# A change to a kernel

A Trainium2 kernel in Tile for eight cores. Each change is traced through the code before it is run; then its result is given, and at the end why.

## The inputs

From the reference program:

~~~python
kernel_name = 'mk_adaln_d1_jaxref_r4_3fd88b'
_drawn_inputs = setup_float32
def setup_float32(seed: int=0):
    np.random.seed(seed)
    _w = jnp.asarray
    def _L0_attn_setup():
        import jax, jax.numpy as jnp
        import numpy as np
        D_MODEL = 256
        NHEAD = 16
        D_K = D_MODEL // NHEAD
        MAX_REL = 256
        key = jax.random.key(0)
        ks = jax.random.split(key, 6)
        B, S = (4, 512)
        s = 1.0 / np.sqrt(D_MODEL)
        x = jax.random.normal(ks[0], (B, S, D_MODEL), dtype=jnp.float32)
        W_qkv = jax.random.normal(ks[1], (D_MODEL, 3 * D_MODEL), dtype=jnp.float32) * s
        b_qkv = jnp.zeros((3 * D_MODEL,), dtype=jnp.float32)
        W_out = jax.random.normal(ks[2], (D_MODEL, D_MODEL), dtype=jnp.float32) * s
        b_out = jnp.zeros((D_MODEL,), dtype=jnp.float32)
        rel_bias = jax.random.normal(ks[3], (2 * MAX_REL + 1, NHEAD), dtype=jnp.float32) * 0.02
        return {'x': x, 'W_qkv': W_qkv, 'b_qkv': b_qkv, 'W_out': W_out, 'b_out': b_out, 'rel_bias': rel_bias}
    _L0_attn_in = _L0_attn_setup()
    def _L0_ffn_setup():
        import jax, jax.numpy as jnp
        import numpy as np
        B, S, H, E, K, I = (4, 512, 256, 8, 2, 1024)
        GATE_EPS = 1e-06
        LN_EPS = 1e-05
        key = jax.random.key(0)
        k0, k1, k2, k3 = jax.random.split(key, 4)
        x = jax.random.normal(k0, (B, S, H), jnp.float32)
        gate_w = jax.random.normal(k1, (E, H), jnp.float32) * np.float32(np.sqrt(2.0 / (H + E)))
        expert_bias = jnp.zeros((E,), jnp.float32)
        w_up = jax.random.normal(k2, (E, I, H), jnp.float32) * np.float32(np.sqrt(2.0 / (H + I)))
        w_down = jax.random.normal(k3, (E, H, I), jnp.float32) * np.float32(np.sqrt(2.0 / (H + I)))
        return {'x': x, 'gate_w': gate_w, 'expert_bias': expert_bias, 'w_up': w_up, 'w_down': w_down}
    _L0_ffn_in = _L0_ffn_setup()
    _L0_c = _w((lambda *s: np.random.randn(*s).astype(np.float32) * 0.05)(8, 256))
    _L0_wmod = _w((lambda *s: np.random.randn(*s).astype(np.float32) * 0.05)(256, 6 * 256) * 256 ** (-0.5))
    _d = {'L0_attn_x': _L0_attn_in['x'], 'L0_attn_W_qkv': _L0_attn_in['W_qkv'], 'L0_attn_b_qkv': _L0_attn_in['b_qkv'], 'L0_attn_W_out': _L0_attn_in['W_out'], 'L0_attn_b_out': _L0_attn_in['b_out'], 'L0_attn_rel_bias': _L0_attn_in['rel_bias'], 'L0_ffn_gate_w': _L0_ffn_in['gate_w'], 'L0_ffn_expert_bias': _L0_ffn_in['expert_bias'], 'L0_ffn_w_up': _L0_ffn_in['w_up'], 'L0_ffn_w_down': _L0_ffn_in['w_down'], 'L0_c': _L0_c, 'L0_wmod': _L0_wmod}
    _x0 = _d['L0_attn_x']
    _d['L0_attn_x'] = jax.random.normal(jax.random.fold_in(jax.random.key(0), 1), (8, 512, 256), dtype=_x0.dtype)
    del _x0
    return _d
def setup_float32(seed=0):
    import zlib
    import numpy as np
    out = dict(_drawn_inputs(seed))
    spreads = {'L0_attn_b_qkv': (0.0, 0.1), 'L0_attn_b_out': (0.0, 0.1), 'L0_ffn_expert_bias': (0.0, 0.1)}
    factors = {'L0_attn_rel_bias': 62.397}
    for name, (base, spread) in spreads.items():
        noise = np.random.default_rng([zlib.crc32(name.encode()), seed]).standard_normal(out[name].shape)
        drawn = base * np.exp(spread * noise) if base else spread * noise
        out[name] = jnp.asarray(drawn.astype(out[name].dtype))
    for name, factor in factors.items():
        out[name] = (out[name] * factor).astype(out[name].dtype)
    return out
def setup_inputs():
    return {k: jnp.asarray(v).astype(jnp.bfloat16) for k, v in setup_float32(0).items()}
~~~

## The kernel

This version passes the check below. Parts that the changes do not touch are left out, as marked.

~~~python
import concourse.bass as bass
import concourse.tile as tile
from concourse import mybir
from concourse.masks import make_identity
from concourse.libnrt import PhysicalAddress, logical_to_physical_core_id
from concourse.replica_groups import get_dma_mask_from_physical
from contextlib import ExitStack
BF = mybir.dt.bfloat16
F16 = mybir.dt.float16
F32 = mybir.dt.float32
I32 = mybir.dt.int32
U32 = mybir.dt.uint32
ALU = mybir.AluOpType
ACT = mybir.ActivationFunctionType
AX = mybir.AxisListType
EN = mybir.EngineType
def input_shard_spec():
    m = ("core_a", "core_b", "hbm")
    return {"L0_attn_x": (m, None, None), "L0_c": (m, None)}
def kernel(tc, ins, outs):
    nc = tc.nc
    x_d = ins["L0_attn_x"]
    out = outs[0]
    S, D, H = 512, 256, 16
    V, G, A, P = nc.vector, nc.gpsimd, nc.scalar, nc.tensor
    with (
        tc.sbuf_pool(name="const", bufs=1) as cp,
        tc.sbuf_pool(name="work", bufs=1) as wp,
        tc.tile_pool(name="dram", bufs=1, space=bass.MemoryType.DRAM) as dp,
    ):
# ... lines 31 to 33 left out
        es2.enter_context(tc.manual_schedule(engines={EN.PE, EN.Activation, EN.DVE, EN.Pool, EN.SP}))
        rel_sb = cp.tile([128, 4, H], BF, name="rel_sb")
        x_sb = wp.tile([128, 4, D], BF, name="x_sb")
        cvec = cp.tile([128, 2], BF, name="cvec")
        wmod = cp.tile([128, 2, 1536], BF, name="wmod")
        rel_last = cp.tile([1, H], BF, name="rel_last")
        wqkv = cp.tile([128, 2, 768], BF, name="wqkv")
        bqkv = cp.tile([1, 768], BF, name="bqkv")
# ... lines 42 to 50 left out
        ident = cp.tile([128, 128], BF, name="ident")
        make_identity(nc, ident[:])
        ones = cp.tile([128, 512], BF, name="ones")
        V.memset(ones[:], 1.0)
        wqk = cp.tile([128, 2, 2, H, 32], BF, name="wqk")
        V.memset(wqk[:], 0.0)
        bqk = cp.tile([1, 2, H, 32], BF, name="bqk")
        V.memset(bqk[:], 0.0)
        epst = cp.tile([128, 1], F32, name="epst")
        V.memset(epst[:], 1e-5)
        v_sb = ap.tile([128, 4, H, 17], BF, name="v_sb")
        G.memset(v_sb[:, :, :, 16:17], 1.0)
        tri = cp.tile([128, 128], BF, name="tri")
        G.affine_select(out=tri[:], in_=ones[:, 0:128], pattern=[[1, 128]], compare_op=ALU.is_ge, fill=0.0, base=0, channel_multiplier=-1)
        bout = cp.tile([1, D], BF, name="bout")
        G.dma_start(out=bout[:], in_=ins["L0_attn_b_out"].rearrange("(o n) -> o n", o=1))
        ebias = cp.tile([8, 1], BF, name="ebias")
        G.dma_start(out=ebias[:], in_=ins["L0_ffn_expert_bias"].rearrange("(n o) -> n o", o=1))
        gate_n = cp.tile([8, D], BF, name="gate_n")
        G.dma_start(out=gate_n[:], in_=ins["L0_ffn_gate_w"][:, :])
        wout = cp.tile([128, 2, D], BF, name="wout")
        G.dma_start(out=wout[:], in_=ins["L0_attn_W_out"].rearrange("(t p) n -> p t n", p=128))
        io512 = cp.tile([128, 512], F16, name="io512")
        G.iota(io512[:], pattern=[[1, 512]], base=1, channel_multiplier=0, allow_small_or_imprecise_dtypes=True)
        io8 = cp.tile([128, 8], F32, name="io8")
        G.iota(io8[:], pattern=[[1, 8]], base=0, channel_multiplier=0, allow_small_or_imprecise_dtypes=True)
        identf = cp.tile([8, 8], F32, name="identf")
        onesf = cp.tile([8, 128], F32, name="onesf")
        G.memset(onesf[:], 1.0)
        rec = wp.tile([128, 4, 2, 2], F32, name="rec")
        for k in range(2):
            G.iota(rec[:, :, k, 0:1], pattern=[[128, 4], [1, 1]], base=1, channel_multiplier=1, allow_small_or_imprecise_dtypes=True)
        zrow = cp.tile([128, 16], F32, name="zrow")
        G.memset(zrow[:], 0.0)
        rec_d = [dp.tile([1024, 2], F32, name=f"rec_d{k}") for k in range(8)]
        ext_d = dp.tile([2, H, 1024], BF, name="ext_d")
        ext = cp.tile([H, 2, 1024], BF, name="ext")
        toep = ap.tile([128, H, 896], BF, name="toep")
        modr = cp.tile([128, 4, D], F32, name="modr")
        hT = ap.tile([128, 2, S], BF, name="hT")
        hTr = ap.tile([128, 2, S], BF, name="hTr")
        qk = ap.tile([128, 2, 4, S], BF, name="qk")
        bcol = cp.tile([128, 8], F32, name="bcol")
        xT = ap.tile([128, 2, S], BF, name="xT")
        o_nat = ap.tile([128, 4, D], BF, name="o_nat")
        oT = ap.tile([128, 2, S], BF, name="oT")
        psp = es.enter_context(tc.psum_pool(name="psS", bufs=3))
        psa = es.enter_context(tc.psum_pool(name="psA", bufs=2))
        def big(shape, dt=F32, name="big"):
            return psp.tile(shape, dt, name=name, tag="s")
        def small(shape, dt=F32, name="small"):
            return psa.tile(shape, dt, name=name, tag="a")
        pwm = small([128, 512], name="pwm")
        def warm(n):
            for _ in range(n):
                P.matmul(pwm[:], lhsT=ones[:, 0:128], rhs=ones[:], start=True, stop=True)
        warm(5)
        pe_ = big([H, 2, 512], name="pe_")
        peA, peB = pe_[:, 0, :], pe_[:, 1, :]
        pev = peA.rearrange("h (p t) -> h p t", t=4)
        P.matmul(peB[:, 0:255], lhsT=rel_sb[0:1, 0, :], rhs=ones[0:1, 0:255], start=True, stop=True)
        P.matmul(peB[:, 255:512], lhsT=rel_last[:], rhs=ones[0:1, 0:257], start=True, stop=True)
        for t in range(4):
            P.matmul(pev[:, :, t], lhsT=rel_sb[:, t, :], rhs=ident[:], start=True, stop=True)
        sc = cp.tile([128, 2], F32, name="sc")
        sch = cp.tile([128, 2], BF, name="sch")
        scl = cp.tile([128, 2], BF, name="scl")
# ... lines 118 to 120 left out
        def load_toep(h0, which=None):
            which = (0 if h0 < 4 else (h0 % 4) // 2) if which is None else which
            src = bass.AP(tensor=ext_d.tensor, offset=ext_d[which, h0:h0 + 1, 0:1].offset, ap=[[1, 128], [1024, 2], [1, 896]])
            nc.sync.dma_start(out=toep[:, h0:h0 + 2, :], in_=src)
        def rstd(mv, name):
            ln = wp.tile([128, 4], F32, name=name + "_ln")
            rs = wp.tile([128, 4], F32, name=name + "_rs")
            A.activation(ln[:], mv[:, :, 1], ACT.Ln, bias=epst[:])
            A.activation(rs[:], ln[:], ACT.Exp, scale=-0.5)
            return rs
        st1 = wp.tile([128, 4, 6], F32, name="st1")
        mv1 = wp.tile([128, 4, 2], F32, name="mv1")
# ... lines 133 to 137 left out
        A.activation(ext[:, 0, 255:767], peA, ACT.Exp)
        nc.sync.dma_start(out=ext_d[0], in_=ext[:, 0, :])
        nmr1 = wp.tile([128, 4], F32, name="nmr1")
        xn = ap.tile([128, 4, D], BF, name="xn")
        V.tensor_scalar(out=sc[:], in0=sc[:], scalar1=1.0, scalar2=None, op0=ALU.add)
        V.reciprocal(sc[:], sc[:])
        V.tensor_tensor(out=sc[:], in0=sc[:], in1=cvec[:], op=ALU.mult)
        V.tensor_copy(sch[:], sc[:])
        V.tensor_tensor(out=scl[:], in0=sc[:], in1=sch[:], op=ALU.subtract)
        V.scalar_tensor_tensor(out=nmr1[:], in0=mv1[:, :, 0], scalar=-1.0, in1=rs1[:], op0=ALU.mult, op1=ALU.mult)
# ... lines 148 to 151 left out
        modc = cp.tile([128, 2, 2, 2], F32, name="modc")
        def mod_cols(x):
            pc = small([128, 4], name="pc")
            for i in range(4):
                k = 0
                c = 6 * x + i
                for t in range(2):
                    for s_ in (sch, scl):
                        P.matmul(pc[:, i:i + 1], lhsT=wmod[:, t, c * 128:(c + 1) * 128], rhs=s_[:, t:t + 1], start=(k == 0), stop=(k == 3))
                        k += 1
            V.tensor_copy(modc[:, x], pc[:].rearrange("p (y z) -> p y z", y=2))
            V.tensor_scalar(out=modc[:, x, 1, :], in0=modc[:, x, 1, :], scalar1=1.0, scalar2=None, op0=ALU.add)
        warm(5)
        mod_cols(0)
        warm(2)
        load_toep(0)
        load_toep(2)
        nc.sync.dma_start(out=wmod[:, :, 512:1536], in_=wm_v[:, :, 512:1536])
        V.tensor_copy(wqk[:, :, :, :, 0:16], wqkv[:, :, 0:512].rearrange("p t (s h d) -> p t s h d", s=2, h=H))
        V.tensor_copy(bqk[:, :, :, 0:16], bqkv[:, 0:512].rearrange("p (s h d) -> p s h d", s=2, h=H))
        pT = [big([128, S], BF, name=f"pT{kh}") for kh in range(2)]
        for kh in range(2):
            for t in range(4):
# ... lines 175 to 177 left out
        for o_, i_ in ((hT[:, 0, :], pT[0][:]), (hTrv[:, 0], pTr[0])):
            V.tensor_scalar(out=o_, in0=i_, scalar1=modc[:, 0, 1, 0:1], scalar2=modc[:, 0, 0, 0:1], op0=ALU.mult, op1=ALU.add)
        for o_, i_ in ((hT[:, 1, :], pT[1][:]), (hTrv[:, 1], pTr[1])):
            A.activation(o_, i_, ACT.Identity, scale=modc[:, 0, 1, 1:2], bias=modc[:, 0, 0, 1:2])
        pb = small([128, 10])
        bqkf = bqk[:].rearrange("p s h d -> p (s h d)")
        for g in range(8):
            P.matmul(pb[:, g:g + 1], lhsT=bqkf[:, g * 128:(g + 1) * 128], rhs=ones[0:1, 0:1], start=True, stop=True)
        for c in range(2):
            P.matmul(pb[:, 8 + c:9 + c], lhsT=bqkv[:, 512 + c * 128:640 + c * 128], rhs=ones[0:1, 0:1], start=True, stop=True)
        V.tensor_copy(bcol[:], pb[:, 0:8])
        bvT = cp.tile([128, 2], BF, name="bvT")
        V.tensor_copy(bvT[:], pb[:, 8:10])
        wqkf = wqk[:].rearrange("p t s h d -> p t (s h d)")
        def qk_half(g, s):
            pq = small([128, S], name="pq")
            c0 = (s * 4 + g) * 128
            for kh in range(2):
                P.matmul(pq[:], lhsT=wqkf[:, kh, c0:c0 + 128], rhs=(hT, hTr)[s][:, kh, :], start=(kh == 0), stop=(kh == 1))
            if s == 0:
                V.tensor_scalar(out=qk[:, 0, g, :], in0=pq[:], scalar1=bcol[:, g:g + 1], scalar2=0.25, op0=ALU.add, op1=ALU.mult)
            else:
                V.tensor_scalar(out=qk[:, 1, g, :], in0=pq[:], scalar1=bcol[:, 4 + g:5 + g], scalar2=None, op0=ALU.add)
        def qk_first():
            pq = [big([128, S], name=f"pq{s_}") for s_ in range(2)]
            for s in range(2):
                c0 = s * 512
                for kh in range(2):
                    P.matmul(pq[s][:], lhsT=wqkf[:, kh, c0:c0 + 128], rhs=(hT, hTr)[s][:, kh, :], start=(kh == 0), stop=(kh == 1))
            V.tensor_scalar(out=qk[:, 0, 0, :], in0=pq[0][:], scalar1=bcol[:, 0:1], scalar2=0.25, op0=ALU.add, op1=ALU.mult)
            A.activation(qk[:, 1, 0, :], pq[1][:], ACT.Identity, bias=bcol[:, 4:5])
        def v_all():
            for i in range(2):
                pv = small([128, 2, D], name="pv")
                for a in range(2):
                    t = 2 * i + a
                    for kh in range(2):
                        P.matmul(pv[:, a, :], lhsT=hTr[:, kh, t * 128:(t + 1) * 128], rhs=wqkv[:, kh, 512:768], start=(kh == 0), stop=(kh == 1))
                V.tensor_copy(v_sb[:, 2 * i:2 * i + 2, :, 0:16], pv[:].rearrange("p t (h d) -> p t h d", h=H))
        scr = cp.tile([128, 2, 2, 128], BF, name="scr")
        sgn = cp.tile([128, 2, D], F32, name="sgn")
        mag = cp.tile([128, 2, D], F32, name="mag")
        woutg = cp.tile([128, 2, D], BF, name="woutg")
        boutg = cp.tile([128, D], BF, name="boutg")
        G.memset(boutg[:], 0.0)
        boutf = cp.tile([1, D], F32, name="boutf")
        gp = cp.tile([8, D], F32, name="gp")
        gs = cp.tile([8, D], F32, name="gs")
        gm = cp.tile([8, 4], F32, name="gm")
        gT = cp.tile([128, 2, 2, 8], BF, name="gT")
        GG = cp.tile([128, 2, 2, 8], BF, name="GG")
        woT = cp.tile([128, 2, D], BF, name="woT")
        boT = cp.tile([128, 2], BF, name="boT")
        bg = cp.tile([128, 2, 8], BF, name="bg")
        G.memset(bg[:], 0.0)
        cst = cp.tile([128, 8], F32, name="cst")
        cdg = cp.tile([8, 8], F32, name="cdg")
        gcb = cp.tile([128, D], F32, name="gcb")
        gsb = cp.tile([128, D], F32, name="gsb")
        def prep0():
            for t in range(2):
                V.tensor_scalar(out=scr[:, t, 0, :], in0=ones[:, 0:128], scalar1=sch[:, t:t + 1], scalar2=None, op0=ALU.mult)
                V.tensor_scalar(out=scr[:, t, 1, :], in0=ones[:, 0:128], scalar1=scl[:, t:t + 1], scalar2=None, op0=ALU.mult)
        def prep0b(q):
            pr = small([128, 512], name="pr")
            k = 0
            for t in range(2):
                for v in range(2):
                    P.matmul(pr[:], lhsT=scr[:, t, v, :], rhs=wmod[:, t, 512 + q * 512:1024 + q * 512], start=(k == 0), stop=(k == 3))
                    k += 1
            V.tensor_copy(modr[:, 2 * q:2 * q + 2, :].rearrange("p a d -> p (a d)"), pr[:])
        def prep1():
            for i, r in enumerate((0, 3)):
                G.tensor_scalar(out=sgn[:, i, :], in0=modr[:, r, :], scalar1=0.0, scalar2=2.0, op0=ALU.is_ge, op1=ALU.mult)
                G.tensor_scalar(out=sgn[:, i, :], in0=sgn[:, i, :], scalar1=-1.0, scalar2=None, op0=ALU.add)
                G.tensor_tensor(out=mag[:, i, :], in0=sgn[:, i, :], in1=modr[:, r, :], op=ALU.mult)
                G.tensor_scalar(out=mag[:, i, :], in0=mag[:, i, :], scalar1=0.25, scalar2=None, op0=ALU.max)
                G.tensor_tensor(out=modr[:, r, :], in0=mag[:, i, :], in1=sgn[:, i, :], op=ALU.mult)
                if i == 0:
                    for t in range(2):
                        G.tensor_tensor(out=woutg[:, t, :], in0=wout[:, t, :], in1=modr[:, 0, :], op=ALU.mult)
                    G.tensor_tensor(out=boutf[:], in0=bout[:], in1=modr[0:1, 0, :], op=ALU.mult)
                    G.tensor_scalar(out=modr[:, 2, :], in0=modr[:, 2, :], scalar1=1.0, scalar2=None, op0=ALU.add)
                    G.tensor_tensor(out=gp[:], in0=gate_n[:], in1=modr[0:8, 2, :], op=ALU.mult)
                    G.tensor_tensor(out=gs[:], in0=gate_n[:], in1=modr[0:8, 1, :], op=ALU.mult)
            G.tensor_tensor(out=gcb[:], in0=modr[:, 3, :], in1=modr[:, 2, :], op=ALU.mult)
            G.tensor_tensor(out=gsb[:], in0=modr[:, 3, :], in1=modr[:, 1, :], op=ALU.mult)
            for k in range(8):
                G.dma_start(out=rec_d[k].rearrange("(p j) c -> p (j c)", p=128), in_=zrow[:])
        def prep2():
            V.tensor_reduce(out=gm[:, 0:1], in_=gp[:], axis=AX.X, op=ALU.add)
            V.tensor_reduce(out=gm[:, 1:2], in_=gs[:], axis=AX.X, op=ALU.add)
            V.tensor_copy(identf[:], ident[0:8, 0:8])
            V.tensor_scalar(out=gm[:, 0:1], in0=gm[:, 0:1], scalar1=1.0 / D, scalar2=None, op0=ALU.mult)
            V.tensor_tensor(out=gm[:, 1:2], in0=gm[:, 1:2], in1=ebias[:], op=ALU.add)
        def prep2c():
            V.tensor_scalar(out=gp[:], in0=gp[:], scalar1=gm[:, 0:1], scalar2=None, op0=ALU.subtract)
            V.tensor_scalar(out=cdg[:], in0=identf[:], scalar1=gm[:, 1:2], scalar2=None, op0=ALU.mult)
        def prep2b():
            pg = small([128, 32])
            for t in range(2):
                P.transpose(pg[:, t * 8:t * 8 + 8], gp[:, t * 128:(t + 1) * 128], identf[:])
            P.matmul(pg[:, 16:24], lhsT=onesf[:], rhs=cdg[:], start=True, stop=True)
            pgv = pg[:, 0:16].rearrange("p (t e) -> p t e", t=2)
            V.tensor_copy(gT[:, :, 0, :], pgv)
            V.tensor_tensor(out=gT[:, :, 1, :], in0=pgv, in1=gT[:, :, 0, :], op=ALU.subtract)
            V.tensor_copy(cst[:], pg[:, 16:24])
        def prep3():
            pw = small([128, 2, D], BF)
            for hc in range(2):
                for cc in range(2):
                    P.transpose(pw[:, hc, cc * 128:(cc + 1) * 128], woutg[:, cc, hc * 128:(hc + 1) * 128], ident[:])
            V.tensor_copy(woT[:], pw[:])
        def prep3b():
            pbv = small([1, D], name="pbv")
            for cc in range(2):
                P.matmul(pbv[:], lhsT=bvT[:, cc:cc + 1], rhs=woutg[:, cc, :], start=(cc == 0), stop=(cc == 1))
            V.tensor_tensor(out=boutg[0:1, :], in0=boutf[:], in1=pbv[:], op=ALU.add)
        def prep4a():
            pg = small([128, 48])
# ... lines 298 to 303 left out
            for hc in range(2):
                P.matmul(pg[:, 40 + hc:41 + hc], lhsT=boutg[0:1, hc * 128:(hc + 1) * 128], rhs=ones[0:1, 0:1], start=True, stop=True)
            V.tensor_copy(boT[:], pg[:, 40:42])
            pgv = pg[:, 0:16].rearrange("p (t e) -> p t e", t=2)
            V.tensor_copy(GG[:, :, 0, :], pgv)
            V.tensor_tensor(out=GG[:, :, 1, :], in0=pgv, in1=GG[:, :, 0, :], op=ALU.subtract)
        def prep4b():
            pg = small([1, 8])
            k = 0
            for hc in range(2):
                for v in range(2):
                    P.matmul(pg[:], lhsT=boT[:, hc:hc + 1], rhs=gT[:, hc, v, :], start=(k == 0), stop=(k == 3))
                    k += 1
            V.tensor_copy(bg[0:1, 0, :], pg[:])
            V.tensor_tensor(out=bg[0:1, 1, :], in0=pg[:], in1=bg[0:1, 0, :], op=ALU.subtract)
        def prep5():
            px = small([128, 2, S], BF)
            for kh in range(2):
                for t in range(4):
                    P.transpose(px[:, kh, t * 128:(t + 1) * 128], x_sb[:, t, kh * 128:(kh + 1) * 128], ident[:])
            V.tensor_copy(xT[:], px[:])
        def o_transpose(c):
            po_ = small([128, S], BF)
            for t in range(4):
                P.transpose(po_[:, t * 128:(t + 1) * 128], o_nat[:, t, c * 128:(c + 1) * 128], ident[:])
            V.tensor_copy(oT[:, c, :], po_[:])
# ... lines 330 to 333 left out
        def unit(u):
            g, kt, k = u // 8, (u // 2) % 4, u % 2
            return g, kt, (k if u // 2 in (0, 15) else 1 - k)
        def plain(u):
            return u >= 8 and unit(u)[2] == 1
        def bias_mm(u, sp):
            g, kt, pr_ = unit(u)
            if plain(u):
                for a in range(2):
                    h = 4 * g + 2 + a
                    P.matmul(sp[:, a, :], lhsT=ident[:], rhs=toep[:, h, 384 - 128 * kt:896 - 128 * kt], start=True, stop=False)
        def score_mm(u, sp):
            g, kt, pr_ = unit(u)
            for a in range(2):
                hh = 2 * pr_ + a
                pl_, ph_ = 32 * hh, 32 * hh + 32
                P.matmul(sp[:, a, :], lhsT=qk[pl_:ph_, 1, g, kt * 128:(kt + 1) * 128], rhs=qk[pl_:ph_, 0, g, :], start=not plain(u), stop=True, tile_position=(pl_, 0))
        def scores(us):
            res = []
            for u in us:
                res.append(big([128, 2, S], name="sp"))
                if u in (18, 24, 26, 28, 30):
                    P.matmul(res[-1][:, 0, :], lhsT=ident[:], rhs=toep[:, 0, 0:512], start=True, stop=True)
                bias_mm(u, res[-1])
            for u, sp in zip(us, res):
                score_mm(u, sp)
            return res
        def softexp(u, sp):
            g, kt, pr_ = unit(u)
            ex = ap.tile([128, 2, S], BF, name="ex", bufs=6)
            if plain(u):
                A.activation(ex[:], sp[:], ACT.Exp)
            else:
                er = ap.tile([128, 2, S], BF, name="er", bufs=3)
                A.activation(er[:], sp[:], ACT.Exp)
                V.tensor_tensor(out=ex[:], in0=er[:], in1=toep[:, 4 * g + 2 * pr_:4 * g + 2 * pr_ + 2, 384 - 128 * kt:896 - 128 * kt], op=ALU.mult)
            return ex
        def av_step(u, ex):
# ... lines 372 to 375 left out
            for a in range(2):
                hh = 2 * pr_ + a
                for t in range(4):
                    first = u % 8 == 0 and a == 0 and t == 0
                    P.matmul(av[:, t, hh, :], lhsT=ex[:, a, t * 128:(t + 1) * 128], rhs=v_sb[:, kt, 4 * g + hh, :],
                             start=first, stop=(kt == 3), skip_group_check=True)
            if u == 31:
                plg_part()
            if u % 8 == 7:
                rc = rc_all[:, g]
                V.reciprocal(rc, av[:, :, :, 16])
                V.tensor_tensor(out=o_nat[:, :, g * 64:(g + 1) * 64].rearrange("p t (h d) -> p t h d", h=4), in0=av[:, :, :, 0:16],
                                in1=rc.rearrange("p t (h o) -> p t h o", o=1).to_broadcast([128, 4, 4, 16]), op=ALU.mult)
                if g == 2:
                    count_in(V, rc_all[:, 0:3].rearrange("p a b c -> p (a b c)"), 48, 128, 1e-30, 1e15, 2)
# ... lines 391 to 394 left out
        flag_i = wp.tile([1, 1], I32, name="flag_i")
        rc_all = ap.tile([128, 4, 4, 4], F32, name="rc_all")
        okr = ap.tile([128, 4], BF, name="okr")
        G.memset(okr[:], 0.0)
        def count_in(E, src, n, p, lo, hi, col):
            okt = ap.tile([128, 64], F32, name="okt", bufs=2)
            okp = ap.tile([128, 64], F32, name="okp", bufs=2)
            E.tensor_scalar(out=okt[0:p, 0:n], in0=src, scalar1=lo, scalar2=None, op0=ALU.is_ge)
            V.scalar_tensor_tensor(out=okp[0:p, 0:n], in0=src, scalar=hi, in1=okt[0:p, 0:n], op0=ALU.is_le, op1=ALU.mult)
            with nc.allow_low_precision("counts up to 64"):
                V.tensor_reduce(out=okr[0:p, col:col + 1], in_=okp[0:p, 0:n], axis=AX.X, op=ALU.add)
        def plg_part():
            nonlocal plg
            if plg is None:
                plg = small([128, 4, 8], name="plg")
            for t in range(4):
                for v in range(2):
                    for kh in range(2):
                        P.matmul(plg[:, t, :], lhsT=xT[:, kh, t * 128:(t + 1) * 128], rhs=gT[:, kh, v, :], start=(t == 0 and v == 0 and kh == 0), stop=False, skip_group_check=True)
                    P.matmul(plg[:, t, :], lhsT=oT[:, 0, t * 128:(t + 1) * 128], rhs=GG[:, 0, v, :], start=False, stop=False, skip_group_check=True)
                    P.matmul(plg[:, t, :], lhsT=ones[:, 0:128], rhs=bg[:, v, :], start=False, stop=False, skip_group_check=True)
        def po_part(i):
            po[i] = big([128, 2, D], name=f"po{i}")
            for a in range(2):
                t = 2 * i + a
                P.matmul(po[i][:, a, :], lhsT=ident[:], rhs=x_sb[:, t, :], start=(a == 0), stop=False, skip_group_check=True)
                P.matmul(po[i][:, a, :], lhsT=ones[:, 0:128], rhs=boutg[:], start=False, stop=False, skip_group_check=True)
                P.matmul(po[i][:, a, :], lhsT=oT[:, 0, t * 128:(t + 1) * 128], rhs=woutg[:, 0, :], start=False, stop=False, skip_group_check=True)
        qk_first()
        V.tensor_copy(ext[:, 1, 0:255], peB[:, 0:255])
        V.tensor_copy(ext[:, 1, 767:1024], peB[:, 255:512])
        V.tensor_copy(ext[:, 1, 255:767], peA)
        nc.sync.dma_start(out=ext_d[1], in_=ext[:, 1, :])
        for h0 in range(4, 16, 2):
            load_toep(h0)
        wup = wp.tile([128, 8, 2, 1024], BF, name="wup")
        wdn = wp.tile([128, 8, 8, D], BF, name="wdn")
        for e in range(8):
            nc.sync.dma_start_transpose(out=wup[:, e], in_=ins["L0_ffn_w_up"][e])
            nc.sync.dma_start_transpose(out=wdn[:, e], in_=ins["L0_ffn_w_down"][e])
        count_in(V, rel_sb[:].rearrange("p t h -> p (t h)"), 64, 128, -30.0, 30.0, 0)
        count_in(V, rel_last[:], 16, 1, -30.0, 30.0, 1)
# ... lines 437 to 454 left out
        st2 = wp.tile([128, 4, 6], F32, name="st2")
        mv2 = wp.tile([128, 4, 2], F32, name="mv2")
        ln2 = wp.tile([128, 4], F32, name="ln2")
        rs2 = wp.tile([128, 4], F32, name="rs2")
        plgs = wp.tile([128, 4, 8], F32, name="plgs")
        x1 = wp.tile([128, 4, D], F32, name="x1")
        nmr = wp.tile([128, 4], F32, name="nmr")
        lg = wp.tile([128, 4, 8], F32, name="lg")
        mx = wp.tile([128, 4, 8], F32, name="mx")
        ix = wp.tile([128, 4, 8], U32, name="ix")
        m12 = wp.tile([128, 2, 4, 8], F32, name="m12")
        M = wp.tile([128, 4, 8], BF, name="M")
        zb = wp.tile([128, 4, D], BF, name="zb")
        el = wp.tile([128, 4, 8], F32, name="el")
        cnt = wp.tile([128, 8], F32, name="cnt")
        offi = wp.tile([128, 8], F32, name="offi")
        off0 = wp.tile([128, 8], F32, name="off0")
        reg_i = wp.tile([1, 16], I32, name="reg_i")
        rk = wp.tile([128, 4, 8], F32, name="rk")
        Pm = [None] * 8
        def build_P(e):
            if Pm[e] is None:
                Pm[e] = wp.tile([128, 4, 512], BF, name="Pm", bufs=2)
            for t in range(4):
                V.tensor_scalar(out=Pm[e][:, t, :], in0=io512[:], scalar1=rk[:, t, e:e + 1], scalar2=None, op0=ALU.is_equal)
        def out_proj():
            for t in range(4):
                P.matmul(po[t // 2][:, t % 2, :], lhsT=oT[:, 1, t * 128:(t + 1) * 128], rhs=woutg[:, 1, :], start=False, stop=True, skip_group_check=True)
            for t in range(4):
                for v in range(2):
                    P.matmul(plg[:, t, :], lhsT=oT[:, 1, t * 128:(t + 1) * 128], rhs=GG[:, 1, v, :], start=False, stop=(v == 1), skip_group_check=True)
        def stats(load_flag=None):
            A.copy(x1[:, 2:4, :], po[1][:])
            for t in range(2):
                V.bn_stats(out=st2[:, t, :], in_=po[t // 2][:, t % 2, :])
            V.tensor_copy(plgs[:], plg[:])
            for t in range(2, 4):
                V.bn_stats(out=st2[:, t, :], in_=po[t // 2][:, t % 2, :])
            A.copy(x1[:, 0:2, :], po[0][:])
            for t in range(4):
                V.bn_aggr(out=mv2[:, t, :], in_=st2[:, t, :])
            if load_flag is not None:
                load_flag()
            A.activation(ln2[:], mv2[:, :, 1], ACT.Ln, bias=epst[:])
            A.activation(rs2[:], ln2[:], ACT.Exp, scale=-0.5)
        def route():
            V.scalar_tensor_tensor(out=nmr[:], in0=mv2[:, :, 0], scalar=-1.0, in1=rs2[:], op0=ALU.mult, op1=ALU.mult)
            for t in range(4):
                A.activation(zb[:, t, :], x1[:, t, :], ACT.Identity, scale=rs2[:, t:t + 1], bias=nmr[:, t:t + 1])
            rsb = rs2[:].rearrange("p (t o) -> p t o", o=1).to_broadcast([128, 4, 8])
            V.tensor_tensor(out=lg[:], in0=plgs[:], in1=rsb, op=ALU.mult)
            V.tensor_tensor(out=lg[:], in0=lg[:], in1=cst[:].rearrange("p (o e) -> p o e", o=1).to_broadcast([128, 4, 8]), op=ALU.add)
            for t in range(4):
                V.max(out=mx[:, t, :], in_=lg[:, t, :])
            for t in range(4):
                V.max_index(out=ix[:, t, :], in_max=mx[:, t, :], in_values=lg[:, t, :])
            iob = io8[:].rearrange("p (o e) -> p o e", o=1).to_broadcast([128, 4, 8])
            for k in range(2):
                V.tensor_tensor(out=m12[:, k], in0=iob, in1=ix[:, :, k:k + 1].to_broadcast([128, 4, 8]), op=ALU.is_equal)
            V.tensor_tensor(out=M[:], in0=m12[:, 0], in1=m12[:, 1], op=ALU.add)
            V.tensor_tensor(out=el[:], in0=lg[:], in1=mx[:, :, 0:1].to_broadcast([128, 4, 8]), op=ALU.subtract)
            prk = small([128, 5, 8], name="prk")
            P.matmul(prk[:, 0:4, :], lhsT=tri[:], rhs=M[:], start=True, stop=False, skip_group_check=True)
            for t in range(4):
                rb = M[:, t:t + 1, :].to_broadcast([128, 4 - t, 8])
                P.matmul(prk[:, t + 1:5, :], lhsT=ones[:, 0:128], rhs=rb, start=False, stop=(t == 3), skip_group_check=True)
            V.tensor_scalar(out=reg_i[:, 0:8], in0=prk[0:1, 4, :], scalar1=1.0, scalar2=None, op0=ALU.max)
            V.tensor_tensor(out=rk[:], in0=prk[:, 0:4, :], in1=M[:], op=ALU.mult)
            V.tensor_copy(cnt[:], prk[:, 4, :])
            build_P(0)
        def safe_attention():
            nm = ap.tile([128, 4], F32, name="nm", bufs=2)
            sm = ap.tile([128, 4], F32, name="sm", bufs=2)
            for h0 in range(0, 16, 2):
                load_toep(h0, 1)
            for h in range(H):
                g, pl_ = h // 4, 32 * (h % 4)
                fe = ap.tile([128, 4, S], BF, name="fe")
                sps_ = []
                for i in range(2):
                    sp = big([128, 2, S], name="fs")
                    for a in range(2):
                        qt = 2 * i + a
                        for kt in range(4):
                            x0 = 384 + 128 * (qt - kt)
                            P.matmul(sp[:, a, kt * 128:(kt + 1) * 128], lhsT=ident[:], rhs=toep[:, h, x0:x0 + 128], start=(kt == 0), stop=False, skip_group_check=True)
                        P.matmul(sp[:, a, :], lhsT=qk[pl_:pl_ + 32, 0, g, qt * 128:(qt + 1) * 128], rhs=qk[pl_:pl_ + 32, 1, g, :], start=False, stop=True, tile_position=(pl_, 0), skip_group_check=True)
                    V.tensor_reduce(out=nm[:, 2 * i:2 * i + 2], in_=sp[:], axis=AX.X, op=ALU.max)
                    sps_.append(sp)
                V.tensor_scalar(out=nm[:], in0=nm[:], scalar1=-1.0, scalar2=None, op0=ALU.mult)
                for qt in range(4):
                    A.activation(fe[:, qt, :], sps_[qt // 2][:, qt % 2, :], ACT.Exp, bias=nm[:, qt:qt + 1], accum_out=sm[:, qt:qt + 1])
                pt = big([128, 4, S], BF, name="ft")
                for qt in range(4):
                    for kt in range(4):
                        P.transpose(pt[:, qt, kt * 128:(kt + 1) * 128], fe[:, qt, kt * 128:(kt + 1) * 128], ident[:])
                ft = ap.tile([128, 4, S], BF, name="ftt")
                V.tensor_copy(ft[:], pt[:])
                pa = big([128, 4, 16], name="fa")
                for qt in range(4):
                    for kt in range(4):
                        P.matmul(pa[:, qt, :], lhsT=ft[:, qt, kt * 128:(kt + 1) * 128], rhs=v_sb[:, kt, h, 0:16], start=(qt == 0 and kt == 0), stop=(kt == 3), skip_group_check=True)
                V.reciprocal(sm[:], sm[:])
                V.tensor_tensor(out=o_nat[:, :, h * 16:(h + 1) * 16], in0=pa[:], in1=sm[:].rearrange("p (t o) -> p t o", o=1).to_broadcast([128, 4, 16]), op=ALU.mult)
        count_in(V, rc_all[:, 3].rearrange("p b c -> p (b c)"), 16, 128, 1e-30, 1e15, 3)
        o_transpose(1)
        pf = small([1, 4], name="pf")
        P.matmul(pf[:], lhsT=ones[:, 0:1], rhs=okr[:], start=True, stop=True)
        with nc.allow_low_precision("counts"):
            V.tensor_reduce(out=flag_i[:], in_=pf[:], axis=AX.X, op=ALU.add)
        out_proj()
        fls = []
        stats(lambda: fls.append(nc.values_load_multi_w_load_instructions(flag_i[0:1, 0:1], min_val=0, max_val=16400, skip_runtime_bounds_check_because="a count of at most 16400 entries")[1][0]))
        fl = fls[0]
        with tc.If(fl < 16400):
            safe_attention()
            o_transpose(0)
            o_transpose(1)
            po_part(0)
            po_part(1)
            plg_part()
            out_proj()
            stats()
        route()
        zs = wp.tile([128, 4], F32, name="zs")
        wsum = wp.tile([128, 4], F32, name="wsum")
        pos = wp.tile([128, 4, 8], F32, name="pos")
        pk = wp.tile([128, 2, 4, 8], F32, name="pk")
        pk2 = wp.tile([128, 2, 4, 8], F32, name="pk2")
        posf = wp.tile([128, 2, 4], F32, name="posf")
        posu = wp.tile([128, 2, 4], U32, name="posu")
        A.activation(el[:], el[:], ACT.Exp)
        A.preload_act_table_set("gelu_and_others")
        es.close()
        mp = es.enter_context(tc.sbuf_pool(name="moe", bufs=1, reuse_waits="tile"))
        psh, ash1, ash2 = [], [], []
        def load_counts(e0, e1):
            _, n = nc.values_load_multi_w_load_instructions(reg_i[0:1, e0:e1], engines=[EN.PE, EN.Activation], min_val=1, max_val=512,
                                                            skip_runtime_bounds_check_because="counts over 512 tokens")
            for e in range(e0, e1):
                psh.append(P.shape_register(e))
                P.move_shape([psh[e]], [[(1, n[e - e0])]])
                ash1.append(A.shape_register(2 * e))
                ash2.append(A.shape_register(2 * e + 1))
                A.move_shape([ash1[e], ash2[e]], [[(1, n[e - e0])], [(1, n[e - e0]), (512, 2)]])
        load_counts(0, 1)
        V.tensor_tensor_scan(out=offi[:], data0=cnt[:], data1=cnt[:], initial=0.0, op0=ALU.add, op1=ALU.bypass)
        V.tensor_tensor(out=off0[:], in0=offi[:], in1=cnt[:], op=ALU.subtract)
        V.tensor_copy(reg_i[:, 8:16], off0[0:1, :])
        build_P(1)
        _, oreg = nc.values_load_multi_w_load_instructions(reg_i[0:1, 8:16], engines=[EN.DVE], min_val=0, max_val=1024, skip_runtime_bounds_check_because="sums of counts over 1024 slots")
        V.tensor_tensor(out=pos[:], in0=rk[:], in1=off0[:].rearrange("p (o e) -> p o e", o=1).to_broadcast([128, 4, 8]), op=ALU.add)
        for k in range(2):
            V.tensor_tensor(out=pk[:, k], in0=pos[:], in1=m12[:, k], op=ALU.mult)
            V.tensor_tensor(out=pk2[:, k], in0=el[:], in1=m12[:, k], op=ALU.mult)
        V.tensor_reduce(out=posf[:], in_=pk[:], axis=AX.X, op=ALU.add)
        V.tensor_scalar(out=posu[:], in0=posf[:], scalar1=-1.0, scalar2=None, op0=ALU.add)
        V.tensor_reduce(out=zs[:], in_=el[:], axis=AX.X, op=ALU.add)
        V.tensor_reduce(out=rec[:, :, :, 1].rearrange("p t k -> p k t"), in_=pk2[:], axis=AX.X, op=ALU.add)
        V.tensor_reduce(out=wsum[:], in_=rec[:, :, :, 1], axis=AX.X, op=ALU.add)
        V.scalar_tensor_tensor(out=wsum[:], in0=zs[:], scalar=1e-6, in1=wsum[:], op0=ALU.mult, op1=ALU.add)
        V.reciprocal(wsum[:], wsum[:])
        V.tensor_tensor(out=rec[:, :, :, 1], in0=rec[:, :, :, 1], in1=wsum[:].rearrange("p (t o) -> p t o", o=1).to_broadcast([128, 4, 2]), op=ALU.mult)
        recs = mp.tile([128, 8, 8, 2], F32, name="recs")
        for k in range(2):
            for t in range(4):
                d = rec_d[4 * k + t]
                G.indirect_dma_start(out=d[:, :], out_offset=bass.IndirectOffsetOnAxis(ap=posu[:, k, t:t + 1], axis=0), in_=rec[:, t, k, :], in_offset=None)
        for j in range(8):
            nc.sync.dma_start(out=recs[:, j], in_=rec_d[j].rearrange("(b p) c -> p b c", p=128))
        yT = mp.tile([128, 2, 1536], BF, name="yT")
        C = mp.tile([128, 8, 512], BF, name="C")
        recv_ = mp.tile([128, 8, 2], F32, name="recv_")
        base = mp.tile([128, 4, D], F32, name="base")
        zf = mp.tile([128, D], F32, name="zf", bufs=2)
        with tc.psum_pool(name="psu", bufs=2) as psu, tc.psum_pool(name="psx", bufs=1) as psx:
            pyT = [psx.tile([128, 512], F32, name=f"pyT{c}") for c in range(2)]
            for c in range(2):
                V.memset(pyT[c][:], 0.0)
            def gather(e, xg, half):
                for t in range(4):
                    P.matmul(xg[half][:].shape_from_register(psh[e]), lhsT=zb[:, t, half * 128:(half + 1) * 128],
                             rhs=Pm[e][:, t, :].shape_from_register(psh[e]), start=(t == 0), stop=(t == 3))
            def xg_out(e, xg, c):
                xs = mp.tile([128, 512], BF, name=f"xs{c}", bufs=2)
                A.activation(xs[:].shape_from_register(ash1[e]), xg[c][:].shape_from_register(ash1[e]), ACT.Identity,
                             scale=modc[:, 1, 1, c:c + 1], bias=modc[:, 1, 0, c:c + 1])
                return xs
            def down(e, hm, q):
                c, ih = q // 2, q % 2
                for ic in range(4 * ih, 4 * ih + 4):
                    P.matmul(pyT[c][:].shape_from_register(psh[e]), lhsT=wdn[:, e, ic, c * 128:(c + 1) * 128],
                             rhs=hm[:, ic, :].shape_from_register(psh[e]), start=(ic == 0), stop=(ic == 7))
            def y_out(e, c, eng=None):
                if eng is A:
                    A.copy(yT[:, c, bass.ds(oregA, 512)], pyT[c][:])
                else:
                    V.tensor_copy(yT[:, c, bass.ds(oreg[e], 512)], pyT[c][:])
            def base_step(t):
                G.tensor_scalar(out=zf[:], in0=x1[:, t, :], scalar1=mv2[:, t, 0:1], scalar2=rs2[:, t:t + 1], op0=ALU.subtract, op1=ALU.mult)
                G.tensor_tensor(out=zf[:], in0=zf[:], in1=gcb[:], op=ALU.mult)
                G.tensor_tensor(out=zf[:], in0=zf[:], in1=gsb[:], op=ALU.add)
                G.tensor_tensor(out=base[:, t, :], in0=zf[:], in1=x1[:, t, :], op=ALU.add)
            xg = [psx.tile([128, 512], F32, name=f"xg{c}") for c in range(2)]
            gather(0, xg, 0)
# ... lines 660 to 663 left out
            for e in range(8):
                hm = mp.tile([128, 8, 512], BF, name="hm", bufs=2)
                xs_next = []
                if e + 1 < 8:
                    xg = [psx.tile([128, 512], F32, name=f"xg{c}") for c in range(2)]
                for j in range(4):
                    pu = psu.tile([128, 2, 512], F32, name="pu")
                    for a in range(2):
                        ic = 2 * j + a
                        for kh in range(2):
                            P.matmul(pu[:, a, :].shape_from_register(psh[e]), lhsT=wup[:, e, kh, ic * 128:(ic + 1) * 128],
                                     rhs=xs[kh][:].shape_from_register(psh[e]), start=(kh == 0), stop=(kh == 1))
                    A.activation(hm[:, 2 * j:2 * j + 2, :].shape_from_register(ash2[e]), pu[:].shape_from_register(ash2[e]), ACT.Gelu)
                    if e + 1 < 8 and j < 2:
                        gather(e + 1, xg, j)
                    if e + 1 < 8 and j in (1, 2):
                        xs_next.append(xg_out(e + 1, xg, j - 1))
                    if j == 1 and e + 2 < 8:
                        build_P(e + 2)
                    if j == 2 and e + 2 < 8:
                        load_counts(e + 2, e + 3)
                    if j == 2 and e == 6:
                        oregA = nc.values_load_multi_w_load_instructions(reg_i[0:1, 15:16], engines=[EN.Activation], min_val=0, max_val=1024,
                                                                         skip_runtime_bounds_check_because="a sum of counts over 1024 slots")[1][0]
                    if hprev is not None:
                        down(e - 1, hprev, j)
                        if j == 1:
                            y_out(e - 1, 0)
                        if j == 3:
                            y_out(e - 1, 1)
                if e < 4:
                    base_step(e)
                if e >= 4:
                    if e == 4:
                        V.tensor_reduce(out=recv_[:], in_=recs[:].rearrange("p j b c -> p b c j"), axis=AX.X, op=ALU.add)
                    for b in {4: (0, 1), 5: (2, 3, 4), 6: (5, 6, 7), 7: ()}[e]:
                        V.tensor_scalar(out=C[:, b, :], in0=io512[:], scalar1=recv_[:, b, 0:1], scalar2=recv_[:, b, 1:2], op0=ALU.is_equal, op1=ALU.mult)
                hprev, xs = hm, xs_next
            def to_slots(b0, pt):
                for b in range(2):
                    for c in range(2):
                        P.transpose(pt[:, b, c * 128:(c + 1) * 128], yT[:, c, (b0 + b) * 128:(b0 + b + 1) * 128], ident[:])
            y = mp.tile([128, 8, D], BF, name="y")
            A.preload_act_table_set("natural_log_exp_and_others")
            pts = [psx.tile([128, 2, D], BF, name=f"pt{i}", tag=f"xg{i}") for i in range(2)]
# ... lines 709 to 718 left out
        mine = [mp.tile([128, D], BF, name=f"mine{t}") for t in range(4)]
        st3 = wp.tile([128, 4, 6], F32, name="st3")
        mv3 = wp.tile([128, 4, 2], F32, name="mv3")
        ln3 = wp.tile([128, 4], F32, name="ln3")
        rs3 = wp.tile([128, 4], F32, name="rs3")
        with tc.psum_pool(name="pst", bufs=2) as pst, tc.psum_pool(name="psc", bufs=1) as psc:
            for i in range(2, 4):
                pt = pst.tile([128, 2, D], BF, name="pt")
# ... lines 727 to 733 left out
            def combine(t):
                pas[t] = psc.tile([128, D], F32, name=f"pa{t}")
                for b in range(8):
                    P.matmul(pas[t][:], lhsT=C[:, b, t * 128:(t + 1) * 128], rhs=y[:, b, :], start=(b == 0), stop=(b == 7))
            def finish_tile(t):
                V.scalar_tensor_tensor(out=mine[t][:], in0=tmps[t][:], scalar=rs3[:, t:t + 1], in1=base[:, t, :], op0=ALU.mult, op1=ALU.add)
            for t in range(4):
                combine(t)
# ... lines 742 to 747 left out
                tmps[t] = mp.tile([128, D], F32, name="tmp", bufs=2)
# ... lines 749 to 753 left out
        every = [mp.tile([128, 7, D], BF, name=f"every{t}") for t in range(4)]
        def store(t, r, n, src):
            nc.sync.dma_start(out=out[r:r + n, t * 128:(t + 1) * 128, :].rearrange("r p d -> p r d"), in_=src)
        with tc.collective(replica_groups=[list(range(8))], shared_outs=[e_[:] for e_ in every], sems=4) as cc:
            for arm in tc.SwitchCoreId([EN.Pool, EN.SP]):
                rank = arm.logical % 8
                chip = [logical_to_physical_core_id(arm.logical - rank + r, arm.node_id_4) for r in range(8)]
# ... lines 761 to 778 left out
~~~

## The check

Each version is built for the chip and then run in the instruction-level simulator with its race detector on. The run must end, and the outputs must be finite and agree with the reference within bounds. A version can fail by a data race, a semaphore race, a deadlock, NaN or inf, wrong values, a read of memory that it has not written, or a refusal by the build. The simulator fills memory that was never written with NaN and refuses most reads of bytes that still belong to an earlier tile. Tile gives a tile its slot at its first write; tiles of one tag take their slots in the order in which the code first writes them, while other ready work may be reordered; a deadlock over slots is found when the kernel is built.

## Change 1, to the kernel above

~~~diff
--- before.py
+++ after.py
@@ -518,6 +518,7 @@
             for t in range(4):
                 rb = M[:, t:t + 1, :].to_broadcast([128, 4 - t, 8])
                 P.matmul(prk[:, t + 1:5, :], lhsT=ones[:, 0:128], rhs=rb, start=False, stop=(t == 3), skip_group_check=True)
+            warm_k(5, 256)
             V.tensor_scalar(out=reg_i[:, 0:8], in0=prk[0:1, 4, :], scalar1=1.0, scalar2=None, op0=ALU.max)
             V.tensor_tensor(out=rk[:], in0=prk[:, 0:4, :], in1=M[:], op=ALU.mult)
             V.tensor_copy(cnt[:], prk[:, 4, :])
@@ -566,6 +567,11 @@
         fls = []
         stats(lambda: fls.append(nc.values_load_multi_w_load_instructions(flag_i[0:1, 0:1], min_val=0, max_val=16400, skip_runtime_bounds_check_because="a count of at most 16400 entries")[1][0]))
         fl = fls[0]
+        def warm_k(n, w=512):
+            pwk = big([128, 512], name="pwk")
+            for _ in range(n):
+                P.matmul(pwk[:, 0:w], lhsT=ones[:, 0:128], rhs=ones[:, 0:w], start=True, stop=True)
+        warm_k(8)
         with tc.If(fl < 16400):
             safe_attention()
             o_transpose(0)
@@ -602,26 +608,29 @@
         V.tensor_tensor(out=off0[:], in0=offi[:], in1=cnt[:], op=ALU.subtract)
         V.tensor_copy(reg_i[:, 8:16], off0[0:1, :])
         build_P(1)
-        _, oreg = nc.values_load_multi_w_load_instructions(reg_i[0:1, 8:16], engines=[EN.DVE], min_val=0, max_val=1024, skip_runtime_bounds_check_because="sums of counts over 1024 slots")
-        V.tensor_tensor(out=pos[:], in0=rk[:], in1=off0[:].rearrange("p (o e) -> p o e", o=1).to_broadcast([128, 4, 8]), op=ALU.add)
-        for k in range(2):
-            V.tensor_tensor(out=pk[:, k], in0=pos[:], in1=m12[:, k], op=ALU.mult)
-            V.tensor_tensor(out=pk2[:, k], in0=el[:], in1=m12[:, k], op=ALU.mult)
-        V.tensor_reduce(out=posf[:], in_=pk[:], axis=AX.X, op=ALU.add)
-        V.tensor_scalar(out=posu[:], in0=posf[:], scalar1=-1.0, scalar2=None, op0=ALU.add)
-        V.tensor_reduce(out=zs[:], in_=el[:], axis=AX.X, op=ALU.add)
-        V.tensor_reduce(out=rec[:, :, :, 1].rearrange("p t k -> p k t"), in_=pk2[:], axis=AX.X, op=ALU.add)
-        V.tensor_reduce(out=wsum[:], in_=rec[:, :, :, 1], axis=AX.X, op=ALU.add)
-        V.scalar_tensor_tensor(out=wsum[:], in0=zs[:], scalar=1e-6, in1=wsum[:], op0=ALU.mult, op1=ALU.add)
-        V.reciprocal(wsum[:], wsum[:])
-        V.tensor_tensor(out=rec[:, :, :, 1], in0=rec[:, :, :, 1], in1=wsum[:].rearrange("p (t o) -> p t o", o=1).to_broadcast([128, 4, 2]), op=ALU.mult)
         recs = mp.tile([128, 8, 8, 2], F32, name="recs")
-        for k in range(2):
-            for t in range(4):
-                d = rec_d[4 * k + t]
-                G.indirect_dma_start(out=d[:, :], out_offset=bass.IndirectOffsetOnAxis(ap=posu[:, k, t:t + 1], axis=0), in_=rec[:, t, k, :], in_offset=None)
-        for j in range(8):
-            nc.sync.dma_start(out=recs[:, j], in_=rec_d[j].rearrange("(b p) c -> p b c", p=128))
+        oreg = []
+        def records():
+            _, regs = nc.values_load_multi_w_load_instructions(reg_i[0:1, 8:16], engines=[EN.DVE], min_val=0, max_val=1024, skip_runtime_bounds_check_because="sums of counts over 1024 slots")
+            oreg.extend(regs)
+            V.tensor_tensor(out=pos[:], in0=rk[:], in1=off0[:].rearrange("p (o e) -> p o e", o=1).to_broadcast([128, 4, 8]), op=ALU.add)
+            for k in range(2):
+                V.tensor_tensor(out=pk[:, k], in0=pos[:], in1=m12[:, k], op=ALU.mult)
+                V.tensor_tensor(out=pk2[:, k], in0=el[:], in1=m12[:, k], op=ALU.mult)
+            V.tensor_reduce(out=posf[:], in_=pk[:], axis=AX.X, op=ALU.add)
+            V.tensor_scalar(out=posu[:], in0=posf[:], scalar1=-1.0, scalar2=None, op0=ALU.add)
+            V.tensor_reduce(out=zs[:], in_=el[:], axis=AX.X, op=ALU.add)
+            V.tensor_reduce(out=rec[:, :, :, 1].rearrange("p t k -> p k t"), in_=pk2[:], axis=AX.X, op=ALU.add)
+            V.tensor_reduce(out=wsum[:], in_=rec[:, :, :, 1], axis=AX.X, op=ALU.add)
+            V.scalar_tensor_tensor(out=wsum[:], in0=zs[:], scalar=1e-6, in1=wsum[:], op0=ALU.mult, op1=ALU.add)
+            V.reciprocal(wsum[:], wsum[:])
+            V.tensor_tensor(out=rec[:, :, :, 1], in0=rec[:, :, :, 1], in1=wsum[:].rearrange("p (t o) -> p t o", o=1).to_broadcast([128, 4, 2]), op=ALU.mult)
+            for k in range(2):
+                for t in range(4):
+                    d = rec_d[4 * k + t]
+                    G.indirect_dma_start(out=d[:, :], out_offset=bass.IndirectOffsetOnAxis(ap=posu[:, k, t:t + 1], axis=0), in_=rec[:, t, k, :], in_offset=None)
+            for j in range(8):
+                nc.sync.dma_start(out=recs[:, j], in_=rec_d[j].rearrange("(b p) c -> p b c", p=128))
         yT = mp.tile([128, 2, 1536], BF, name="yT")
         C = mp.tile([128, 8, 512], BF, name="C")
         recv_ = mp.tile([128, 8, 2], F32, name="recv_")
@@ -680,6 +689,8 @@
                         xs_next.append(xg_out(e + 1, xg, j - 1))
                     if j == 1 and e + 2 < 8:
                         build_P(e + 2)
+                        if e == 0:
+                            records()
                     if j == 2 and e + 2 < 8:
                         load_counts(e + 2, e + 3)
                     if j == 2 and e == 6:
~~~

### Trace

1. The diff in order.
 - Hunk 1: `warm_k(5, 256)` in `route()`, between the `prk` matmuls and their first reader. It touches one tile of `psp`, tag "s".
 - Hunk 2: defines `warm_k` and calls `warm_k(8)` after `stats(...)` and before `tc.If(fl < 16400)`. Tag "s" again, with `ones` as both operands.
 - Hunk 3: moves the DVE load of `reg_i[8:16]`, the position/weight arithmetic, eight scatters and eight `recs` loads into `records()`. `oreg` becomes a list filled by `extend`. `recs = mp.tile(...)` stays outside.
 - Hunk 4: calls `records()` at `e == 0`, `j == 1`, after `build_P(2)`.

2. Names first. `route` is defined above `warm_k`, but `route()` is called after the If, when `warm_k` is bound in the enclosing function. `big` is bound much earlier. `records` is defined before the expert loop. `oreg.extend(regs)` mutates the list without rebinding it, so it needs no `nonlocal`. `y_out` reads `oreg[e]` from the same list. All names resolve.

3. PSUM size and legality of the warm matmuls. `pwk` is `[128, 512]` F32 = 2048 bytes per partition, one bank. Tag "s" slots are already sized by `[128, 2, S]` F32 = 4096 bytes, two banks. The pools stay at 3*2 + 2*1 = 8 banks. `pwk[:, 0:w]` with w=512 or 256 stays in one bank; `lhsT` is 128x128 BF and `rhs` is 128xw BF, both in SBUF and written by `V.memset(ones[:], 1.0)`. Each matmul has `start=True, stop=True`, the form already used in `warm`. The output is never read, so no unwritten column is read either.

4. Can `warm_k(8)` deadlock on a slot? Big tiles around it are `po[0]`, `po[1]` and the earlier score tiles. The last score tile is freed by the exponential of unit 31, before `out_proj()`. The `po` tiles are freed by `A.copy(x1...)` and `bn_stats`, traced inside `stats` before the warm call. Those readers wait on `out_proj` matmuls, which are earlier on PE. Whichever of three slots `pwk` gets, its wait points backwards. Closed by `stats(...)` standing above `warm_k(8)`.

5. Does the warm tile overwrite `po` or `plg` data still wanted? `plg` is a `small` tile in another pool, read by `V.tensor_copy(plgs[:], plg[:])`. If `pwk` takes a `po` slot, it is a later tile of the same tag and waits for the old readers. After the If only `x1`, `plgs`, `mv2` and `rs2` are read, all in SBUF. No stale read arises.

6. The branch. On entry, `safe_attention` writes `fs`, `fs`, `ft`, `fa` under tag "s". At most two `fs` tiles are live together; `pwk` has no reader and its last access is on PE, so it is released before them. Then `po_part(0)`, `po_part(1)` take two slots. Three slots still suffice with the rotation shifted by one. The flag load happens inside `stats`, so the warm matmuls sit between load and branch and do not touch `flag_i`.

7. `warm_k(5, 256)` in `route`. PE order is: `prk` group, five warm matmuls, then later `gather(0, ...)`. Does a `start=True` here clear `prk` bits? On the Trainium skill's PSUM page a `first_mm` clears only the 2 KiB bank that holds its output; `prk` is in `psA`, `pwk` in `psS`, so banks differ. The `prk` group is also complete, its last matmul having t=3 and `stop=True`. DVE reads `prk` while PE writes another bank, which is not a collision. The DVE reads depend on the `prk` matmuls, and those precede.

8. After `es.close()` the banks pass to `psu` and `psx`. Could `V.memset(pyT[c][:], 0.0)` meet a warm matmul in flight in the same bank? These are tiles in PSUM pools opened after the old ones closed, and every semaphore for such reuse is generated from tracked accesses. `pwk` is a normal tracked tile, with five writes on PE as its accesses. The `reuse_waits="tile"` option belongs to `mp`, an SBUF pool. There is also DVE's issue order: `memset` follows DVE's `prk` reads, but this alone would not order the warm matmuls; the pool reuse wait does.

9. Moved reads of registers. Loop by hand: e=0, j=0: no `y_out`. e=0, j=1: `gather(1, xg, 1)`, `xg_out(1, xg, 0)`, `build_P(2)`, `records()`. At this point `oreg` has 8 entries. e=1, j=1: `y_out(0, 0)` reads `oreg[0]`; j=3 reads it again. e=4: `y_out(3, ...)` reads `oreg[3]`. e=7: `y_out(6, ...)` reads `oreg[6]`. The first trip needs `hprev is not None`; its initialisation is among left-out lines 660 to 663, but `down(-1, ...)` at e=0 would make no sense. So the registers exist before their first printed use.

10. Values read by `records()`. `reg_i[:, 8:16]` is written by the unmoved `V.tensor_copy(reg_i[:, 8:16], off0[0:1, :])`. `rk`, `m12` come from `route()`, `el` from `A.activation(el[:], el[:], ACT.Exp)`. Does anything between overwrite them? `build_P` only reads `rk`; `load_counts` only reads `reg_i`; `xg_out` reads `modc`. `rec[..., 0]` holds the Pool iota and is not rewritten. `off0` has no later writer. Values are unchanged.

11. Could `records()` wait for something behind it? Before it on DVE is `build_P(2)`, which takes `Pm[0]`'s slot and waits for `gather(0)`, issued before the loop in part (the second half presumably in the left-out lines). ACT's exponential of `el` was issued far earlier. Pool scatters wait on `posu` and `rec` from DVE and on the zero fills of `rec_d`. SP loads wait on the scatters. Nothing before `records()` on Pool or SP needs its results except in program order. PE does not wait on records: `gather(1)` needs `Pm[1]`, built by the unmoved `build_P(1)`. PE's next need from DVE is `gather(2)` at e=1, satisfied by `build_P(2)`, which stands before it. No cycle.

12. Consumers of `recs` and `base`. `V.tensor_reduce(out=recv_[:], in_=recs[:]...)` at e=4 reads all 8 j blocks, each loaded by `recs[:, j]` from `rec_d[j]`, a full 1024x2 table. The call at e=0 precedes it by four experts, and the DMA completion waits follow the tiles. Every scatter still has its own `rec_d`, with zero fill before it, and DRAM tiles are tracked, so zero, scatter, load remain ordered. `base_step(0)` comes after the scatters on Pool and touches `zf`, `base`, not `rec`.

13. `recs` is now first written after `yT`'s declaration and after `xs`, `hm` writes. It is a bufs=1 tile under its own name, so slot order within a tag does not change: 8*8*2*4 = 512 bytes, as before. `pos`, `pk`, `posu` and the rest are bufs=1 tiles of the still-open `wp`. If `recs` lies on bytes of a closed pool, the tile-wise reuse wait falls on the SP DMA, whose old users all finished in the attention part, issued earlier.

14. DVE quadrant rule: every two-input DVE instruction moved starts at partition 0, so no differing start quadrants. The scatter's descriptors are made by the Q7 cores and may be delayed by DVE 2-port modes, which costs time only. `posu` values remain distinct slots per expert offset, from the same arithmetic. ACT's `oregA` load at e=6 reads `reg_i[0:1, 15:16]`, unmoved.

15. Weighing. `av_step` and `prep4a` are partly left out and are not altered. The riskiest new access is the second `pwk` write just before the banks change pools; its tracked PE writes, awaited on reuse by `pyT`, close it. The next is `oreg[e]`, closed by `records()` at e=0 before `y_out(0, 0)` at e=1. No fault was found, and the forecast is that the version runs through with the same values.

Verdict before the run: it passes the check (chance of passing: 90 in 100).

### Result

The version passed the check.

## Why change 1 passed

A near version deadlocked:

~~~text
concourse.bass_interp.DeadlockException: Deadlock detected!
Tile fs_1154 (needed by I-1142, BassTileConditionalBlock from kernel.py::575) is waiting for a slot of tag 's' of pool 'psS' (bufs=3); only 1 of that tag's slots is held (by pwk_1133), but this control-flow block can't start until as many are free as its body uses.
If the tiles on a line above must be live at the same time, raise bufs= for their tag or give some of them another tag.
Core 0, ins I-2324, InstTensorScalarPtr from kernel.py::501 deadlocked waiting for instruction I-2320, InstBNStatsAggregate from kernel.py::495 to complete in instruction I-2324
[cut]
~~~

From that version to this one:

~~~diff
--- before.py
+++ after.py
@@ -568,6 +568,6 @@
         stats(lambda: fls.append(nc.values_load_multi_w_load_instructions(flag_i[0:1, 0:1], min_val=0, max_val=16400, skip_runtime_bounds_check_because="a count of at most 16400 entries")[1][0]))
         fl = fls[0]
-        pwk = big([128, 512], name="pwk")
         def warm_k(n, w=512):
+            pwk = big([128, 512], name="pwk")
             for _ in range(n):
                 P.matmul(pwk[:, 0:w], lhsT=ones[:, 0:128], rhs=ones[:, 0:w], start=True, stop=True)
~~~

The place that could most easily have broken is the warm tile of tag "s" beside `tc.If(fl < 16400)`. The rule comes from the message: the conditional block "can't start until as many are free as its body uses". `psS` has `bufs=3`. In the near version `pwk = big([128, 512], name="pwk")` stood once, outside `warm_k`, so the matmuls of `warm_k(8)` before the If and of `warm_k(5, 256)` in `route()` after it wrote one tile. Its life spanned the block. The message says that one slot "is held (by pwk_1133)", and `fs` in `safe_attention` waits. The slot could come free only after matmuls placed behind the block, and the block needed that slot; the body likely uses all three, since it writes `fs` twice and then `ft` and `fa` per head.

In the passing version the allocation is the first line inside `warm_k`, so each call makes its own tile. The one from `warm_k(8)` has its last access before the If and is released there; the one in `route()` is first written after the If. With the slots of `po[0]` and `po[1]` given up by `stats(...)`, all three can be free when the block starts. The move of `records()` keeps its order too: it runs at `e == 0`, and `oreg[0]` is first used at e=1.

On a chip. No chip run of this version is shown, and a pass in the simulator leaves that open.

The trace in hindsight. Steps 4 and 6 decided it. Step 6 states that `pwk`'s "last access is on PE, so it is released before them", which holds because `pwk` is allocated inside `warm_k`; the step does not quote that line.

Step 6 says "Three slots still suffice with the rotation shifted by one", counting live tiles inside the branch. The message's condition is stricter: here the slots of tag "s" that the body uses must be free before the block starts. They are, so the finding stands.

Step 5 is false in "After the If only `x1`, `plgs`, `mv2` and `rs2` are read": `route()` also reads `cst`, `io8`, `tri` and `ones`, and later code more. None is in PSUM, so nothing changes.

Steps 9 and 11 leaned on left-out lines for `hprev` and the second half of `gather(0)`; the pass settles both for the simulator.

To carry over. When filler matmuls are added on both sides of a Tile If whose body uses all slots of the same PSUM tag, check that no one filler tile of that tag is written both before and after the block, because that tile holds a slot while the block needs them all.
